# A change to a kernel

A Trainium2 kernel in Tile for eight cores. Each change is traced through the code before it is run; then its result is given, and at the end why.

## The inputs

From the reference program:

~~~python
kernel_name = 'mk_seq_preln_d1_jaxref_r8_a2981b'
_drawn_inputs = setup_float32
def setup_float32(seed: int=0):
    np.random.seed(seed)
    _w = jnp.asarray
    def _L0_attn_setup():
        import jax, jax.numpy as jnp
        import numpy as np
        D_K, D_MODEL, NUM_HEADS = (64, 128, 16)
        def _xavier(key, shape):
            fan_in, fan_out = (shape[-2], shape[-1])
            limit = float(np.sqrt(6.0 / (fan_in + fan_out)))
            return jax.random.uniform(key, shape, jnp.float32, -limit, limit)
        key = jax.random.key(0)
        kx, kq, kk, kv, ko = jax.random.split(key, 5)
        x = jax.random.normal(kx, (2, 256, D_MODEL), dtype=jnp.float32)
        w_q = _xavier(kq, (NUM_HEADS, D_MODEL, D_K))
        w_k = _xavier(kk, (NUM_HEADS, D_MODEL, D_K))
        w_v = _xavier(kv, (NUM_HEADS, D_MODEL, D_K))
        w_o = _xavier(ko, (NUM_HEADS * D_K, D_MODEL))
        return {'x': x, 'w_q': w_q, 'w_k': w_k, 'w_v': w_v, 'w_o': w_o}
    _L0_attn_in = _L0_attn_setup()
    def _L0_ffn_setup():
        import math
        import jax, jax.numpy as jnp
        import numpy as np
        B, S, D, F, E = (8, 256, 128, 512, 8)
        CAPACITY_FACTOR = 1.0
        key = jax.random.key(0)
        k1, k2, k3, k4 = jax.random.split(key, 4)
        x = jax.random.normal(k1, (B, S, D), dtype=jnp.float32)
        Wr = jax.random.normal(k2, (D, E), dtype=jnp.float32) * (1.0 / math.sqrt(D))
        W1 = jax.random.normal(k3, (E, D, F), dtype=jnp.float32) * (1.0 / math.sqrt(D))
        W2 = jax.random.normal(k4, (E, F, D), dtype=jnp.float32) * (1.0 / math.sqrt(F))
        return {'x': x, 'Wr': Wr, 'W1': W1, 'W2': W2}
    _L0_ffn_in = _L0_ffn_setup()
    _d = {'L0_attn_x': _L0_attn_in['x'], 'L0_attn_w_q': _L0_attn_in['w_q'], 'L0_attn_w_k': _L0_attn_in['w_k'], 'L0_attn_w_v': _L0_attn_in['w_v'], 'L0_attn_w_o': _L0_attn_in['w_o'], 'L0_ffn_Wr': _L0_ffn_in['Wr'], 'L0_ffn_W1': _L0_ffn_in['W1'], 'L0_ffn_W2': _L0_ffn_in['W2']}
    _x0 = _d['L0_attn_x']
    _d['L0_attn_x'] = jax.random.normal(jax.random.fold_in(jax.random.key(0), 1), (4, 1024, 128), dtype=_x0.dtype)
    del _x0
    return _d
def setup_float32(seed=0):
    import zlib
    import numpy as np
    out = dict(_drawn_inputs(seed))
    spreads = {}
    factors = {}
    for name, (base, spread) in spreads.items():
        noise = np.random.default_rng([zlib.crc32(name.encode()), seed]).standard_normal(out[name].shape)
        drawn = base * np.exp(spread * noise) if base else spread * noise
        out[name] = jnp.asarray(drawn.astype(out[name].dtype))
    for name, factor in factors.items():
        out[name] = (out[name] * factor).astype(out[name].dtype)
    return out
def setup_inputs():
    return {k: jnp.asarray(v).astype(jnp.bfloat16) for k, v in setup_float32(0).items()}
~~~

## The kernel

This version passes the check below.

~~~python
import contextlib
import ml_dtypes
import numpy as np
import concourse.bass as bass
import concourse.tile as tile
from concourse import mybir
from concourse.libnrt import (
    PhysicalAddress,
    get_dma_mask_from_physical,
    logical_to_physical_core_id,
)
F32 = mybir.dt.float32
BF16 = mybir.dt.bfloat16
U32 = mybir.dt.uint32
ACTF = mybir.ActivationFunctionType
ALU = mybir.AluOpType
AX = mybir.AxisListType
POOL = mybir.EngineType.Pool
CHIP = [list(range(8))]
E_N = 8
S_BUFS, M_BUFS = 5, 3
CAP = 512.0
EPS = 1e-5
def input_shard_spec():
    return {"L0_attn_x": (("core_a", "core_b"), None, None)}
def route(arm, target_rank):
    rank = arm.logical % 8
    lg = arm.logical - rank + target_rank
    pd = logical_to_physical_core_id(lg, arm.node_id_4, trn_type="TRN2")
    pa = PhysicalAddress.from_phys(pd)
    mask = get_dma_mask_from_physical(arm.pa.phys, pd)
    return pa, mask
class Clocks:
    def __init__(self, m, s):
        self.pe = self.dve = self.act = 0
        self.m, self.s = [0] * m, [0] * s
        self.mi = self.si = self.none = 0
        self.exps_left = 64
        self.use_s = False
    def slot_free(self, kind):
        m = self.m[self.mi % len(self.m)]
        if kind == "any" and self.exps_left == 0:
            return min(m, self.s[self.si % len(self.s)])
        return m
    def do_task(self, start, cost, kind):
        self.pe = start + cost
        self.use_s = (
            kind == "any" and self.exps_left == 0
            and self.s[self.si % len(self.s)] < self.m[self.mi % len(self.m)]
        )
    def pick(self):
        if self.exps_left == 0 and self.act + 480 < self.dve + 598:
            return "act"
        return "dve"
    def evac(self, eng, cost):
        t = max(getattr(self, eng), self.pe + 200) + cost
        setattr(self, eng, t)
        if self.use_s:
            self.s[self.si % len(self.s)] = t + 150
            self.si += 1
        else:
            self.m[self.mi % len(self.m)] = t + 150
            self.mi += 1
        return t + 150
    def qk_start(self, ready, k):
        n = len(self.s)
        f = [self.s[(self.si + i) % n] for i in range(4)]
        return max(self.pe, ready, f[0], f[1], max(f[2], f[3]) - 380 if k > 1 else 0)
    def do_qk(self, start, k):
        n = len(self.s)
        t = start + 110
        ends = []
        for _ in range(k):
            f = [(self.si + i) % n for i in range(2)]
            t = max(t, self.s[f[0]], self.s[f[1]]) + 264
            for k in f:
                self.act = max(self.act, t + 200) + 478
                self.s[k] = self.act + 150
            self.si += 2
            ends.append(self.act + 150)
            self.exps_left -= 1
        self.pe = t + 110
        return ends
def popcount(x):
    return bin(x).count("1")
def kernel(tc, ins, outs):
    nc = tc.nc
    x_in = ins["L0_attn_x"]
    wq_in, wk_in, wv_in = ins["L0_attn_w_q"], ins["L0_attn_w_k"], ins["L0_attn_w_v"]
    wo_in = ins["L0_attn_w_o"]
    wr_in, w1_in, w2_in = ins["L0_ffn_Wr"], ins["L0_ffn_W1"], ins["L0_ffn_W2"]
    out = outs[0]
    with (
        tc.sbuf_pool(name="const", bufs=1) as cp,
        tc.sbuf_pool(name="work", bufs=2) as wp,
        tc.psum_pool(name="psS", bufs=S_BUFS) as psS,
        tc.psum_pool(name="psM", bufs=M_BUFS) as psM,
    ):
        xt = cp.tile([128, 8, 128], BF16, name="xt")
        for hf, eng in ((0, nc.sync), (1, nc.scalar)):
            eng.dma_start(
                out=xt[:, 4 * hf:4 * hf + 4, :],
                in_=x_in[0, 512 * hf:512 * hf + 512, :].rearrange("(p j) d -> p j d", j=4),
            )
        nc.scalar.preload_act_table_set("natural_log_exp_and_others")
        spid = nc.sync.partition_id()
        spar = spid % 2
        wk = cp.tile([128, 8, 64], BF16, name="wk")
        wq = cp.tile([128, 8, 64], BF16, name="wq")
        wv = cp.tile([128, 8, 64], BF16, name="wv")
        for t, src in ((wk, wk_in), (wq, wq_in), (wv, wv_in)):
            nc.sync.dma_start(out=t[:], in_=src[bass.ds(spar * 8, 8), :, :].rearrange("h d k -> d h k"))
        wo = cp.tile([128, 4, 128], BF16, name="wo")
        nc.sync.dma_start(out=wo[:], in_=wo_in[bass.ds(spar * 512, 512), :].rearrange("(g p) d -> p g d", p=128))
        tri = np.repeat(np.tril(np.ones((8, 8), np.float32), -1), 4, axis=1)
        tri = nc.inline_tensor(np.repeat(tri[:, :, None], 128, axis=2).astype(ml_dtypes.bfloat16), name="tri8")
        prevb = cp.tile([32, 128], BF16, name="prevb")
        nc.sync.dma_start(out=prevb[:], in_=tri[bass.ds(spid, 1), :, :].rearrange("o r m -> (o r) m"))
        wr = cp.tile([128, 8], BF16, name="wr")
        nc.sync.dma_start(out=wr[:], in_=wr_in[:, :])
        w1 = cp.tile([128, E_N, 512], BF16, name="w1")
        w2 = cp.tile([128, E_N, 4, 128], BF16, name="w2")
        for g in range(2):
            es = slice(4 * g, 4 * g + 4)
            nc.sync.dma_start(out=w1[:, es], in_=w1_in[es, :, :].rearrange("e d f -> d e f"))
            nc.sync.dma_start(out=w2[:, es], in_=w2_in[es, :, :].rearrange("e (p t) d -> p e t d", t=4))
        w1v = w1[:].rearrange("d e (p t) -> d e t p", t=4)
        ppar = nc.gpsimd.partition_id() % 2
        ident = cp.tile([128, 128], BF16, name="ident")
        nc.gpsimd.memset(ident[:], 1.0)
        nc.gpsimd.affine_select(
            out=ident[:], in_=ident[:], compare_op=ALU.is_equal, fill=0.0, base=0,
            pattern=[[-1, 128]], channel_multiplier=1,
        )
        vaug = [cp.tile([128, 8, 2, 65], BF16, name=f"vaug{i}") for i in range(4)]
        for v in vaug:
            nc.gpsimd.memset(v[:, :, :, 64:65], 1.0)
        lst = cp.tile([128, 128], BF16, name="lst")
        nc.gpsimd.memset(lst[:], 1.0)
        nc.gpsimd.affine_select(
            out=lst[:], in_=lst[:], compare_op=ALU.is_gt, fill=0.0, base=0,
            pattern=[[1, 128]], channel_multiplier=-1,
        )
        iota8 = cp.tile([128, 8], U32, name="iota8")
        nc.gpsimd.iota(iota8[:], pattern=[[1, 8]], base=0, channel_multiplier=0, allow_small_or_imprecise_dtypes=True)
        epst = cp.tile([128, 1], F32, name="epst")
        nc.vector.memset(epst[:], EPS)
        sel = cp.tile([128, 4, 128], BF16, name="sel")
        nc.vector.memset(sel[:], 0.0)
        for j in range(4):
            nc.vector.memset(sel[:, j, j:j + 1], 1.0)
        sim = Clocks(M_BUFS, S_BUFS)
        psend = cp.tile([128, 4, 128], BF16, name="psend")
        precv = cp.tile([128, 4, 128], BF16, name="precv")
        cnt_send = cp.tile([4, 8], BF16, name="cnt_send")
        cnt_recv = cp.tile([32, 8], BF16, name="cnt_recv")
        osend = cp.tile([128, 4, 128], BF16, name="osend")
        orecvA = cp.tile([128, 8, 3, 128], BF16, name="orecvA")
        orecvB = cp.tile([128, 8, 1, 128], BF16, name="orecvB")
        nc.gpsimd.memset(orecvA[:], 0.0)
        nc.gpsimd.memset(orecvB[:], 0.0)
        def mslot(shape, dt, name):
            if sim.use_s:
                t = psS.tile([128, 4, 128], F32, name="S", tag="S")
                return t[:] if len(shape) == 3 and shape[1] == 4 else t[:, :shape[1], :]
            return psM.tile(shape, dt, name=name, tag="M")[:]
        xn = cp.tile([128, 8, 128], BF16, name="xn")
        xnT = [cp.tile([128, 512], BF16, name=f"xnT{i}") for i in range(2)]
        base = [cp.tile([128, 2, 128], F32, name=f"base{j}") for j in range(4)]
        lnt = []
        for hf in range(2):
            lnt.append([
                cp.tile(shp, F32, name=f"ln{hf}{i}") for i, shp in enumerate(([128, 4, 6], [128, 4, 2], [128, 4], [128, 4], [128, 4]))
            ])
        def ln1_stats(hf, js):
            st = lnt[hf][0]
            for j in js:
                nc.vector.bn_stats(st[:, j, :], xt[:, 4 * hf + j, :])
        def ln1_rstd(hf):
            st, mv, lnv, rstd, nb = lnt[hf]
            for j in range(4):
                nc.vector.bn_aggr(mv[:, j, :], st[:, j, :])
            nc.scalar.activation(lnv[:], mv[:, :, 1], ACTF.Ln, bias=epst[:])
            nc.scalar.activation(rstd[:], lnv[:], ACTF.Exp, scale=-0.5)
        def ln1_norm(hf, js):
            st, mv, lnv, rstd, nb = lnt[hf]
            if js[0] == 0:
                nc.vector.scalar_tensor_tensor(nb[:], mv[:, :, 0], -1.0, rstd[:], op0=ALU.mult, op1=ALU.mult)
                nc.scalar.activation(
                    xn[:, 4 * hf + 3, :], xt[:, 4 * hf + 3, :], ACTF.Identity, bias=nb[:, 3:4], scale=rstd[:, 3:4]
                )
            for j in js:
                b = 4 * hf + j
                nc.vector.tensor_scalar(
                    xn[:, b, :], xt[:, b, :], mv[:, j, 0:1], rstd[:, j:j + 1], op0=ALU.subtract, op1=ALU.mult
                )
        def ln1_tp(hf):
            tp = mslot([128, 4, 128], BF16, "tp")
            for j in range(4):
                nc.tensor.transpose(tp[:, j, :], xn[:, 4 * hf + j, :], ident[:])
            nc.vector.tensor_copy(xnT[hf][:].rearrange("d (j p) -> d j p", j=4), tp)
        def ln1_base():
          for j in range(4):
            for hf in range(2):
                nc.gpsimd.tensor_tensor(base[j][:, hf], xt[:, 4 * hf + j], xn[:, 4 * hf + j], op=ALU.add)
        warm = cp.tile([128, 256], BF16, name="warm")
        nc.vector.memset(warm[:], 0.0)
        KT = [[cp.tile([128, 512], BF16, name=f"KT{i}_{c}") for c in range(2)] for i in range(4)]
        QT = [cp.tile([128, 2, 512], BF16, name=f"QT{i}") for i in range(4)]
        QL = [cp.tile([128, 2, 128], BF16, name=f"QL{i}") for i in range(4)]
        def hpw(w, hp):
            return w[:, 2 * hp:2 * hp + 2, :].rearrange("d h k -> d (h k)")
        def evac(eng, dst, src):
            if eng == "act":
                nc.scalar.copy(dst, src)
            else:
                nc.vector.tensor_copy(dst, src)
        def proj_kq(w, hp, dst, hf, eng="dve"):
            ps = mslot([128, 512], F32, "pj")
            nc.tensor.matmul(ps, lhsT=hpw(w, hp), rhs=xnT[hf][:], start=True, stop=True)
            evac(eng, dst, ps)
        def proj_v(hp, hf, eng="dve"):
            ps = mslot([128, 4, 128], F32, "pv")
            for j in range(4):
                nc.tensor.matmul(
                    ps[:, j, :], lhsT=xnT[hf][:, 128 * j:128 * j + 128], rhs=hpw(wv, hp), start=True, stop=True
                )
            evac(eng, vaug[hp][:, 4 * hf:4 * hf + 4, :, 0:64], ps.rearrange("p j (h k) -> p j h k", h=2))
        def last_q(hp):
            nc.gpsimd.tensor_copy(QL[hp][:, 0, :], QT[hp][:, bass.ds(ppar, 1), 384:512].rearrange("p o c -> p (o c)"))
            nc.gpsimd.tensor_copy(QL[hp][:, 1, :], QT[hp][:, bass.ds(1 - ppar, 1), 384:512].rearrange("p o c -> p (o c)"))
        rdy = {}
        def proj_task(hp, parts):
            for kind, hf in parts:
                yield 0, 264
                if kind == "k":
                    proj_kq(wk, hp, KT[hp][hf][:], hf)
                elif kind == "q":
                    proj_kq(wq, hp, QT[hp][:, hf, :], hf)
                else:
                    proj_v(hp, hf)
                rdy[kind, hp, hf] = sim.evac("dve", 598)
                if kind == "q" and ("q", hp, 1 - hf) in rdy:
                    last_q(hp)
        zb = [cp.tile([128, 512], BF16, name=f"zb{i}") for i in range(8)]
        rcs = cp.tile([128, 8, 8], F32, name="rcs")
        def qcols(hp, qb):
            if qb % 4 == 3:
                return QL[hp][:, qb // 4, :]
            return QT[hp][:, qb // 4, 128 * (qb % 4):128 * (qb % 4) + 128]
        def qk(hp, qb, kh):
            q = qcols(hp, qb)
            p = wp.tile([128, 2, 4, 128], BF16, name="P", tag="P", bufs=12)
            s = [psS.tile([128, 4, 128], F32, name="S", tag="S") for _ in range(2)]
            for k in range(4):
                for i in range(2):
                    nc.tensor.matmul(
                        s[i][:, k, :], lhsT=KT[hp][kh][64 * i:64 * i + 64, 128 * k:128 * k + 128],
                        rhs=q[64 * i:64 * i + 64, :], start=True, stop=True,
                    )
            for i in range(2):
                nc.scalar.activation(p[:, i], s[i][:], ACTF.Exp, scale=0.125)
            return p
        def pv_mms(o, hp, kh, p):
            for i in range(2):
                for k in range(4):
                    nc.tensor.matmul(
                        o[:, i, :], lhsT=p[:, i, k, :], rhs=vaug[hp][:, 4 * kh + k, i, :],
                        start=(kh == 0 and i == 0 and k == 0), stop=(kh == 1 and k == 3), skip_group_check=True,
                    )
        def pv_norm(o, hp, qb):
            rc = rcs[:, qb, 2 * hp:2 * hp + 2]
            nc.vector.reciprocal(rc, o[:, :, 64])
            nc.vector.tensor_tensor(
                zb[qb][:, 128 * hp:128 * hp + 128].rearrange("p (i k) -> p i k", i=2),
                o[:, :, 0:64], rc[:, :, None].to_broadcast([128, 2, 64]), op=ALU.mult,
            )
        part = [cp.tile([128, 2, 128], F32, name=f"part{j}") for j in range(3)]
        OH = cp.tile([128, 4, 8], BF16, name="OH")
        prob = cp.tile([128, 4], F32, name="prob")
        hres = cp.tile([128, 4, 128], F32, name="hres")
        hpre = cp.tile([128, 4, 128], F32, name="hpre")
        ysb = cp.tile([128, 4, 128], F32, name="ysb")
        zrdy = {}
        zT3 = cp.tile([128, 4, 128], BF16, name="zT3")
        def z_last(hps):
            yield max(zrdy[3]), 66 * len(hps)
            tp = mslot([128, 4, 128], BF16, "ztp")
            for g in hps:
                nc.tensor.transpose(tp[:, g, :], zb[3][:, 128 * g:128 * g + 128], ident[:])
            nc.vector.tensor_copy(zT3[:, hps[0]:hps[-1] + 1, :], tp[:, hps[0]:hps[-1] + 1, :])
            r = sim.evac("dve", 68 + 66 * len(hps))
            if hps[-1] < 3:
                return
            yield r, 264
            a = mslot([128, 128], F32, "attn")
            for g in range(4):
                nc.tensor.matmul(a, lhsT=zT3[:, g, :], rhs=wo[:, g, :], start=(g == 0), stop=(g == 3))
            nc.vector.tensor_tensor(hres[:, 3, :], a, hpre[:, 3, :], op=ALU.add)
            last_own(sim.evac("dve", 200))
        def z_attn(qb, then=None):
            yield max(zrdy[qb]), 264
            tp = mslot([128, 4, 128], BF16, "ztp")
            for g in range(4):
                nc.tensor.transpose(tp[:, g, :], zb[qb][:, 128 * g:128 * g + 128], ident[:])
            zT = wp.tile([128, 4, 128], BF16, name="zT")
            nc.vector.tensor_copy(zT[:], tp)
            r = sim.evac("dve", 331)
            yield r, 264
            a = mslot([128, 128], F32, "attn")
            for g in range(4):
                nc.tensor.matmul(a, lhsT=zT[:, g, :], rhs=wo[:, g, :], start=(g == 0), stop=(g == 3))
            j, hf = qb % 4, qb // 4
            if j < 3:
                nc.vector.tensor_copy(part[j][:, hf, :], a)
            else:
                nc.vector.tensor_copy(psend[:, 3, :], a)
            r = sim.evac("dve", 200)
            if then is not None:
                then(r)
        def moe(j, hready):
            if j < 3:
                nc.vector.tensor_tensor(hres[:, j, :], hpre[:, j, :], precv[:, j, :], op=ALU.add)
            h = hres[:, j, :]
            st = wp.tile([128, 6], F32, name="st2")
            mv = wp.tile([128, 2], F32, name="mv2")
            nc.vector.bn_stats(st[:], h)
            nc.vector.bn_aggr(mv[:], st[:])
            lnv = wp.tile([128, 1], F32, name="lnv2")
            rstd = wp.tile([128, 1], F32, name="rstd2")
            nc.scalar.activation(lnv[:], mv[:, 1:2], ACTF.Ln, bias=epst[:])
            nc.scalar.activation(rstd[:], lnv[:], ACTF.Exp, scale=-0.5)
            h2 = wp.tile([128, 128], BF16, name="h2")
            sim.act += 290 if sim.exps_left else 0
            nc.vector.tensor_scalar(h2[:], h, mv[:, 0:1], rstd[:], op0=ALU.subtract, op1=ALU.mult)
            yield hready + 2000, 66
            tp = mslot([128, 128], BF16, "h2tp")
            nc.tensor.transpose(tp, h2[:], ident[:])
            h2T = wp.tile([128, 128], BF16, name="h2T", bufs=3)
            nc.vector.tensor_copy(h2T[:], tp)
            hT_ready = sim.evac("dve", 130)
            yield hT_ready, 30
            lg = mslot([128, 8], F32, "lg")
            nc.tensor.matmul(lg, lhsT=h2T[:], rhs=wr[:], start=True, stop=True)
            lgs = wp.tile([128, 8], F32, name="lgs")
            nc.vector.tensor_copy(lgs[:], lg)
            sim.evac("dve", 75)
            mx = wp.tile([128, 8], F32, name="mx")
            nc.vector.max(mx[:], lgs[:])
            mi = wp.tile([128, 8], U32, name="mi")
            nc.vector.max_index(mi[:], mx[:], lgs[:])
            nc.vector.tensor_tensor(
                OH[:, j, :], iota8[:], mi[:, 0:1].to_broadcast([128, 8]), op=ALU.is_equal
            )
            ohf = wp.tile([128, 8], F32, name="ohf", bufs=3)
            nc.gpsimd.tensor_copy(ohf[:], OH[:, j, :])
            nmx = wp.tile([128, 1], F32, name="nmx")
            nc.vector.tensor_scalar(nmx[:], mx[:, 0:1], -1.0, None, op0=ALU.mult)
            ex = wp.tile([128, 8], F32, name="ex")
            se = wp.tile([128, 1], F32, name="se")
            nc.scalar.activation(ex[:], lgs[:], ACTF.Exp, bias=nmx[:], accum_out=se[:])
            sim.dve += 400
            sim.act += 290
            rdy["oh"] = sim.dve + 150
            nc.vector.reciprocal(prob[:, j:j + 1], se[:])
            nc.vector.tensor_scalar(OHp[:, j, :], ohf[:], prob[:, j:j + 1], None, op0=ALU.mult)
            if j == 3:
                rdy["oh3"] = sim.dve
                add(23, ranks())
                sim.dve += 530 * len(deferred)
                rdy["flush"] = True
            add(30 + j, experts(j, h2T, hT_ready, ohf))
        def window():
            return sim.exps_left == 0 and "oh3" not in rdy
        def experts(j, h2T, hT_ready, ohf):
            hs, hsr = {}, {}
            def up(e):
                ps = mslot([128, 4, 128], F32, "hT")
                for t in range(4):
                    nc.tensor.matmul(ps[:, t, :], lhsT=w1v[:, e, t, :], rhs=h2T[:], start=True, stop=True)
                hs[e] = wp.tile([128, 4, 128], BF16, name="hs", tag="hs", bufs=18)
                eng = "act" if window() else sim.pick()
                if eng == "act":
                    nc.scalar.activation(hs[e][:], ps, ACTF.Relu)
                else:
                    nc.vector.tensor_scalar(hs[e][:], ps, 0.0, None, op0=ALU.max)
                hsr[e] = sim.evac(eng, 598 if eng == "dve" else 480)
            def select(y, e):
                acc = ysb[:, j, :]
                for i in range(2):
                    if e + i == 0:
                        nc.vector.tensor_scalar(acc, y[:, 0, :], ohf[:, 0:1], None, op0=ALU.mult)
                    else:
                        nc.vector.scalar_tensor_tensor(
                            acc, y[:, i, :], ohf[:, e + i:e + i + 1], acc, op0=ALU.mult, op1=ALU.add
                        )
            held = []
            def down(e):
                hold = window()
                if hold and held:
                    y = held.pop()
                elif hold:
                    full = mslot([128, 4, 128], F32, "y")
                    y = full[:, 0:2, :]
                    held.append(full[:, 2:4, :])
                    sim.evac("none", 4000)
                else:
                    y = mslot([128, 2, 128], F32, "y")
                for i in range(2):
                    for t in range(4):
                        nc.tensor.matmul(
                            y[:, i, :], lhsT=hs[e + i][:, t, :], rhs=w2[:, e + i, t, :],
                            start=(t == 0), stop=(t == 3),
                        )
                if hold:
                    deferred.append(lambda: select(y, e))
                else:
                    select(y, e)
                    sim.evac("dve", 526)
            order = ["u0", "u1", "u2", "d0", "u3", "u4", "d2", "u5", "u6", "d4", "u7", "d6"]
            for o in order:
                e = int(o[1])
                if o[0] == "u":
                    yield hT_ready, 264, "any"
                    up(e)
                else:
                    yield hsr[e + 1], 528, "any"
                    down(e)
        deferred = []
        cf = cp.tile([128, 4], F32, name="cf")
        OHp = cp.tile([128, 4, 8], F32, name="OHp")
        def ranks():
            bc = lambda ap, n: ap[:, None, :].to_broadcast([ap.shape[0], n, 8])
            yield rdy["oh"], 30
            cps = mslot([128, 8], F32, "cps")
            for j in range(4):
                nc.tensor.matmul(cps, lhsT=sel[:, j, :], rhs=OH[:, j, :], start=(j == 0), stop=(j == 3))
            nc.vector.tensor_copy(cnt_send[:], cps[0:4, :])
            r = sim.evac("dve", 73)
            exchange_counts()
            while deferred:
                deferred.pop(0)()
            yield 0, 120
            rk = mslot([128, 4, 8], F32, "rk")
            for j in range(4):
                nc.tensor.matmul(
                    rk, lhsT=lst[:], rhs=bc(OH[:, j, :], 4), start=(j == 0), stop=False, skip_group_check=True
                )
                if j < 3:
                    nc.tensor.matmul(
                        rk[:, j + 1:4, :], lhsT=ident[:], rhs=bc(OH[:, j, :], 3 - j),
                        start=False, stop=False, skip_group_check=True,
                    )
            sim.evac("none", 3500)
            yield r + 1800, 150
            nc.tensor.matmul(
                rk, lhsT=prevb[:], rhs=bc(cnt_recv[:], 4), start=False, stop=True, skip_group_check=True
            )
            kp = cp.tile([128, 4, 8], F32, name="kp")
            nc.vector.scalar_tensor_tensor(kp[:], rk, CAP, OHp[:], op0=ALU.is_lt, op1=ALU.mult)
            nc.vector.tensor_reduce(cf[:], kp[:], axis=AX.X, op=ALU.add)
            for j in range(3):
                nc.vector.scalar_tensor_tensor(
                    osend[:, j, :], ysb[:, j, :], cf[:, j:j + 1], hres[:, j, :], op0=ALU.mult, op1=ALU.add
                )
            gather(0)
            sim.dve = max(sim.dve, sim.pe + 200) + 1100
        PA = 4
        with tc.collective(
            replica_groups=CHIP,
            shared_outs=[precv[:], cnt_recv[:], orecvA[:], orecvB[:]],
            sems=PA + 3,
        ) as cc:
            s_cnt, s_outA, s_outB = cc.sems[PA:PA + 3]
            def send_pair(j):
                n = None
                for arm in tc.SwitchCoreId([POOL], n=256):
                    rank = arm.logical % 8
                    pa, mask = route(arm, rank ^ 1)
                    n = popcount(mask) if n is None else n
                    assert n == popcount(mask)
                    cc.remote_dma(
                        precv[:, j, :], psend[:, j, :], remote_sem=cc.sems[j],
                        pid=pa.pnc, routing_id=pa.rid, dma_engine_mask=mask,
                    )
                cc.wait_inc(cc.sems[j], n, acquire=[precv[:]])
            def exchange_counts():
                inc = cc.remote_dma_broadcast_einops(
                    cnt_recv[:], cnt_send[:], remote_sem=s_cnt, repeat="R p f -> S (R p) f"
                )
                cc.wait_inc(s_cnt, inc, acquire=[cnt_recv[:]])
            ov = out[:, :, :].rearrange("b s d -> (b s) d").rearrange("(r p j) d -> p r j d", r=8, j=4)
            parts = [(slice(0, 3), orecvA, s_outA), (slice(3, 4), orecvB, s_outB)]
            def gather(g):
                js, rv, sem = parts[g]
                for arm in tc.SwitchCoreId([POOL], n=256):
                    rank = arm.logical % 8
                    if rank == 0:
                        cnt = 0
                        for r in range(1, 8):
                            lg = arm.logical + r
                            ps_ = logical_to_physical_core_id(lg, arm.node_id_4, trn_type="TRN2")
                            cnt += popcount(get_dma_mask_from_physical(ps_, arm.pa.phys))
                        cc.wait_inc(sem, cnt, acquire=[rv[:]])
                    else:
                        pa, mask = route(arm, 0)
                        cc.remote_dma(
                            rv[:, rank], osend[:, js, :], remote_sem=sem,
                            pid=pa.pnc, routing_id=pa.rid, dma_engine_mask=mask,
                        )
                nc.scalar.dma_start(out=ov[:, 0, js], in_=osend[:, js, :])
                nc.sync.dma_start(out=ov[:, 1:8, js], in_=rv[:, 1:8])
            tasks = []
            def add(prio, gen):
                try:
                    tasks.append([prio, gen, next(gen)])
                except StopIteration:
                    pass
                tasks.sort(key=lambda t: t[0])
            def pair_done(j):
                def go(r):
                    o = lambda t, r: t[:, bass.ds(r, 1), :].rearrange("p o d -> p (o d)")
                    nc.gpsimd.tensor_copy(psend[:, j, :], o(part[j], 1 - ppar))
                    nc.gpsimd.tensor_tensor(hpre[:, j, :], o(part[j], ppar), o(base[j], ppar), op=ALU.add)
                    send_pair(j)
                    add(22, moe(j, r + 1500))
                return go
            def last_pre(r):
                send_pair(3)
                nc.gpsimd.tensor_tensor(
                    hpre[:, 3, :], base[3][:, bass.ds(ppar, 1), :].rearrange("p o d -> p (o d)"), precv[:, 3, :],
                    op=ALU.add,
                )
            def last_own(r):
                add(25, moe(3, r))
            then = {4: pair_done(0), 5: pair_done(1), 6: pair_done(2), 7: last_pre}
            units = [(0, 0, 0), (0, 1, 0), (0, 2, 0), (0, 0, 1), (0, 1, 1), (0, 2, 1), (0, 4, 0), (0, 4, 1)]
            seq = [(1, (0, 4, 1)), (2, (0, 4)), (3, (0, 4)), (2, (1,)), (3, (1,))]
            seq += [(hp, (5,)) for hp in range(4)] + [(hp, (2,)) for hp in range(1, 4)]
            seq += [(hp, (qb,)) for qb in (6, 7, 3) for hp in range(4)]
            for hp, qbs in seq:
                for qb in qbs:
                    units += [(hp, qb, 0), (hp, qb, 1)]
            P, eprev = {}, {}
            with tc.manual_schedule(engines={mybir.EngineType.PE, mybir.EngineType.DVE}):
                wps = psS.tile([128, 4, 128], F32, name="S", tag="S")
                for _ in range(16):
                    nc.tensor.matmul(
                        wps[:, 0:2, :].rearrange("p a b -> p (a b)"), lhsT=warm[:, 0:128], rhs=warm[:],
                        start=True, stop=True,
                    )
                ln1_stats(0, range(4))
                ln1_rstd(0)
                ln1_stats(1, range(3))
                ln1_norm(0, range(3))
                ln1_stats(1, [3])
                ln1_rstd(1)
                ln1_tp(0)
                proj_kq(wq, 0, QT[0][:, 0, :], 0, "act")
                ln1_norm(1, [0])
                proj_kq(wk, 0, KT[0][0][:], 0, "dve")
                rdy["k", 0, 0] = rdy["q", 0, 0] = 0
                ln1_norm(1, [1, 2])
                ends = sim.do_qk(0, 1)
                for u, e in zip(units[:1], ends):
                    P[u] = qk(*u)
                    eprev[u] = e
                ln1_tp(1)
                sim.pe += 220
                sim.mi += 4
            ln1_base()
            stack = contextlib.ExitStack()
            stack.enter_context(tc.manual_schedule(engines={mybir.EngineType.PE}))
            if True:
                pend = []
                def unit_ready(u):
                    hp, qb, kh = u
                    k = [("k", hp, kh)] + [("q", hp, h) for h in ((0, 1) if qb % 4 == 3 else (qb // 4,))]
                    return max(rdy[x] if x in rdy else 1e12 for x in k)
                def pv_ready(hp):
                    return max(rdy.get(("v", hp, h), 1e12) for h in range(2))
                def pv_task(hp, qb, ready):
                    p0, p1 = P.pop((hp, qb, 0)), P.pop((hp, qb, 1))
                    last = (hp, qb) == (3, 3)
                    if last:
                        yield ready[0], 264
                        o = mslot([128, 2, 65], F32, "O")
                        pv_mms(o, hp, 0, p0)
                        sim.evac("none", 1000)
                        yield ready[1], 264
                        pv_mms(o, hp, 1, p1)
                        pv_norm(o, hp, qb)
                        r = max(sim.dve, sim.pe + 200) + 290
                        sim.dve = r
                        zrdy[qb].append(r + 150)
                    else:
                        yield max(ready[1], pv_ready(hp)), 528
                        o = mslot([128, 2, 65], F32, "O")
                        pv_mms(o, hp, 0, p0)
                        pv_mms(o, hp, 1, p1)
                        pv_norm(o, hp, qb)
                        zrdy.setdefault(qb, []).append(sim.evac("dve", 290))
                    n = len(zrdy[qb])
                    if qb == 3:
                        if n == 3:
                            add(7, z_last([0, 1, 2]))
                        elif n == 4:
                            add(7, z_last([3]))
                    elif n == 4:
                        add(10 if qb == 7 else 20, z_attn(qb, then.get(qb)))
                sim.dve = sim.pe + 500
                add(5, proj_task(0, [("k", 1), ("q", 1)]))
                add(5.1, proj_task(1, [("k", 0), ("q", 0)]))
                add(5.2, proj_task(0, [("v", 0), ("v", 1)]))
                add(5.3, proj_task(1, [("k", 1), ("q", 1), ("v", 0), ("v", 1)]))
                for hp in range(2, 4):
                    add(5.4 + 2 * (hp - 2), proj_task(hp, [("k", 0), ("q", 0), ("k", 1), ("q", 1)]))
                    add(8 + 0.1 * hp, proj_task(hp, [("v", 0), ("v", 1)]))
                ui = 1
                while ui < len(units) or tasks or pend:
                    for it in list(pend):
                        if pv_ready(it[0]) < 1e12:
                            pend.remove(it)
                            add(7 if it[1] == 3 else 8, pv_task(*it))
                    best = None
                    if ui < len(units):
                        grp = units[ui:ui + 2]
                        st = sim.qk_start(max(unit_ready(u) for u in grp), len(grp))
                        if st < 1e11:
                            best = (st, None)
                    if best is None or best[0] > sim.pe + 40:
                        for t in tasks:
                            r0 = t[2][0]() if callable(t[2][0]) else t[2][0]
                            st = max(sim.pe, r0, sim.slot_free(t[2][2] if len(t[2]) > 2 else "m"))
                            if best is None or (best[0] > sim.pe + 40 and st < best[0] - 40):
                                best = (st, t)
                    st, t = best
                    if t is None:
                        ends = sim.do_qk(st, len(grp))
                        for u, e in zip(grp, ends):
                            P[u] = qk(*u)
                            eprev[u] = e
                            if u[2] == 1:
                                pend.append((u[0], u[1], (eprev[u[0], u[1], 0], e)))
                        ui += len(grp)
                        if ui == len(units):
                            stack.close()
                    else:
                        hi = tc.high_priority() if t[0] in (7, 10, 23, 24, 25) else contextlib.nullcontext()
                        sim.do_task(st, t[2][1], t[2][2] if len(t[2]) > 2 else "m")
                        with hi:
                            try:
                                t[2] = next(t[1])
                            except StopIteration:
                                tasks.remove(t)
            nc.vector.scalar_tensor_tensor(
                osend[:, 3, :], ysb[:, 3, :], cf[:, 3:4], hres[:, 3, :], op0=ALU.mult, op1=ALU.add
            )
            gather(1)
~~~

## The check

Each version is built for the chip and then run in the instruction-level simulator with its race detector on. The run must end, and the outputs must be finite and agree with the reference within bounds. A version can fail by a data race, a semaphore race, a deadlock, NaN or inf, wrong values, a read of memory that it has not written, or a refusal by the build. The simulator fills memory that was never written with NaN and refuses most reads of bytes that still belong to an earlier tile. Tile gives a tile its slot at its first write; tiles of one tag take their slots in the order in which the code first writes them, while other ready work may be reordered; a deadlock over slots is found when the kernel is built.

## Change 1, to the kernel above

~~~diff
--- before.py
+++ after.py
@@ -19,6 +19,7 @@
 CHIP = [list(range(8))]
 E_N = 8
 S_BUFS, M_BUFS = 5, 3
+SLACK = 300
 CAP = 512.0
 EPS = 1e-5
 def input_shard_spec():
@@ -38,6 +39,8 @@
         self.exps_left = 64
         self.use_s = False
     def slot_free(self, kind):
+        if kind is None:
+            return 0
         m = self.m[self.mi % len(self.m)]
         if kind == "any" and self.exps_left == 0:
             return min(m, self.s[self.si % len(self.s)])
@@ -52,16 +55,22 @@
         if self.exps_left == 0 and self.act + 480 < self.dve + 598:
             return "act"
         return "dve"
-    def evac(self, eng, cost):
+    def hold(self):
+        if self.use_s:
+            ref = (self.s, self.si % len(self.s))
+            self.si += 1
+        else:
+            ref = (self.m, self.mi % len(self.m))
+            self.mi += 1
+        ref[0][ref[1]] = 1e9
+        return ref
+    def release(self, ref, eng, cost):
         t = max(getattr(self, eng), self.pe + 200) + cost
         setattr(self, eng, t)
-        if self.use_s:
-            self.s[self.si % len(self.s)] = t + 150
-            self.si += 1
-        else:
-            self.m[self.mi % len(self.m)] = t + 150
-            self.mi += 1
+        ref[0][ref[1]] = t + 150
         return t + 150
+    def evac(self, eng, cost):
+        return self.release(self.hold(), eng, cost)
     def qk_start(self, ready, k):
         n = len(self.s)
         f = [self.s[(self.si + i) % n] for i in range(4)]
@@ -395,28 +404,34 @@
                             acc, y[:, i, :], ohf[:, e + i:e + i + 1], acc, op0=ALU.mult, op1=ALU.add
                         )
             held = []
-            def down(e):
-                hold = window()
-                if hold and held:
-                    y = held.pop()
-                elif hold:
-                    full = mslot([128, 4, 128], F32, "y")
-                    y = full[:, 0:2, :]
-                    held.append(full[:, 2:4, :])
-                    sim.evac("none", 4000)
-                else:
-                    y = mslot([128, 2, 128], F32, "y")
-                for i in range(2):
-                    for t in range(4):
-                        nc.tensor.matmul(
-                            y[:, i, :], lhsT=hs[e + i][:, t, :], rhs=w2[:, e + i, t, :],
-                            start=(t == 0), stop=(t == 3),
-                        )
-                if hold:
-                    deferred.append(lambda: select(y, e))
-                else:
-                    select(y, e)
-                    sim.evac("dve", 526)
+            def down(e, i):
+                if i == 0:
+                    hold = window()
+                    if hold and held:
+                        y, ref = held.pop()
+                    elif hold:
+                        ref = sim.hold()
+                        full = mslot([128, 4, 128], F32, "y")
+                        y = full[:, 0:2, :]
+                        held.append((full[:, 2:4, :], ref))
+                    else:
+                        ref = sim.hold()
+                        y = mslot([128, 2, 128], F32, "y")
+                    cur[:] = [y, ref, hold]
+                y, ref, hold = cur
+                for t in range(4):
+                    nc.tensor.matmul(
+                        y[:, i, :], lhsT=hs[e + i][:, t, :], rhs=w2[:, e + i, t, :],
+                        start=(t == 0), stop=(t == 3),
+                    )
+                if i == 1:
+                    if hold:
+                        deferred.append(lambda: select(y, e))
+                        ref[0][ref[1]] = sim.pe + 4000
+                    else:
+                        select(y, e)
+                        sim.release(ref, "dve", 526)
+            cur = []
             order = ["u0", "u1", "u2", "d0", "u3", "u4", "d2", "u5", "u6", "d4", "u7", "d6"]
             for o in order:
                 e = int(o[1])
@@ -424,8 +439,10 @@
                     yield hT_ready, 264, "any"
                     up(e)
                 else:
-                    yield hsr[e + 1], 528, "any"
-                    down(e)
+                    yield hsr[e], 264, "any"
+                    down(e, 0)
+                    yield hsr[e + 1], 264, None
+                    down(e, 1)
         deferred = []
         cf = cp.tile([128, 4], F32, name="cf")
         OHp = cp.tile([128, 4, 8], F32, name="OHp")
@@ -581,25 +598,14 @@
                     return max(rdy.get(("v", hp, h), 1e12) for h in range(2))
                 def pv_task(hp, qb, ready):
                     p0, p1 = P.pop((hp, qb, 0)), P.pop((hp, qb, 1))
-                    last = (hp, qb) == (3, 3)
-                    if last:
-                        yield ready[0], 264
-                        o = mslot([128, 2, 65], F32, "O")
-                        pv_mms(o, hp, 0, p0)
-                        sim.evac("none", 1000)
-                        yield ready[1], 264
-                        pv_mms(o, hp, 1, p1)
-                        pv_norm(o, hp, qb)
-                        r = max(sim.dve, sim.pe + 200) + 290
-                        sim.dve = r
-                        zrdy[qb].append(r + 150)
-                    else:
-                        yield max(ready[1], pv_ready(hp)), 528
-                        o = mslot([128, 2, 65], F32, "O")
-                        pv_mms(o, hp, 0, p0)
-                        pv_mms(o, hp, 1, p1)
-                        pv_norm(o, hp, qb)
-                        zrdy.setdefault(qb, []).append(sim.evac("dve", 290))
+                    yield max(ready[0], pv_ready(hp)), 264
+                    ref = sim.hold()
+                    o = mslot([128, 2, 65], F32, "O")
+                    pv_mms(o, hp, 0, p0)
+                    yield ready[1], 264, None
+                    pv_mms(o, hp, 1, p1)
+                    pv_norm(o, hp, qb)
+                    zrdy.setdefault(qb, []).append(sim.release(ref, "dve", 290))
                     n = len(zrdy[qb])
                     if qb == 3:
                         if n == 3:
@@ -629,9 +635,12 @@
                         if st < 1e11:
                             best = (st, None)
                     if best is None or best[0] > sim.pe + 40:
+                        lim = best[0] + SLACK if best else 1e12
                         for t in tasks:
                             r0 = t[2][0]() if callable(t[2][0]) else t[2][0]
                             st = max(sim.pe, r0, sim.slot_free(t[2][2] if len(t[2]) > 2 else "m"))
+                            if st + t[2][1] > lim:
+                                continue
                             if best is None or (best[0] > sim.pe + 40 and st < best[0] - 40):
                                 best = (st, t)
                     st, t = best
~~~

### Trace

**Step 1. Hunks in order.**
- `SLACK = 300`: a Python constant for the emission model.
- `slot_free`: returns 0 for kind `None`.
- `Clocks.evac` becomes `hold` (advances `mi` or `si`, marks the slot 1e9) plus `release`. Model only.
- `down(e)` becomes `down(e, i)`: tags "M" or "S", the `held` and `deferred` lists, and a new `cur`.
- The experts loop has two yields per down, 264 each, the second of kind `None`.
- `pv_task`: one path in two halves, tile `O` of tag "M" kept open across a yield.
- Chooser: a `lim` filter.

No semaphore, DMA, SBUF tile or collective changes.

**Step 2. `hold` and `release` against `mslot`.** Could the model and the real tag differ? `do_task` sets `self.use_s` before `next(t[1])`. In `pv_task` and `down(e, 0)`, `sim.hold()` is followed at once by `mslot`, which reads the same `use_s`. `hold` does not alter it. For kind `m`, `use_s` is False, so `O` lies in M. For kind `None` it is False and no `mslot` follows. Old `evac` equals `release(hold())`: the 1e9 mark is overwritten on the same slot. The old arithmetic is kept.

**Step 3. An open `O` tile and a fourth M tile.** Under manual PE order a deadlock would need four M tiles emitted with the first still open. Take m = [0,0,0], mi = 0. The pv first half gives m[0] = 1e9, mi = 1. Two more tasks take slots 1 and 2, so mi = 3. Then `slot_free("m")` reads m[0] = 1e9. The open pv's second half has kind `None`, hence st = max(pe, ready[1]), which is finite. A 1e9 task can only be chosen if no finite one exists, since `st < best[0] - 40` replaces it. An open half always supplies that finite one, or a QK group does. The second half needs `p1`, whose QK and exp were emitted before: `pend.append` runs only at `u[2] == 1`, after both `P[u] = qk(*u)`. With several pv halves open each has its own finite second half. The fourth tile is not emitted before the first closes.

**Step 4. Accumulation in `O`.** The first half starts with `start=(kh == 0 and i == 0 and k == 0)`; later matmuls lack it. Work emitted between the halves opens other tiles, and two live tiles never share a bank. The Trainium skill says a `first_mm` clears bits only in the 2 KiB bank and quadrants written. So bits of `O` survive the gap. The group for i=1 finds its bits clear on columns 65–129 and overwrites, then accumulates. The second half has `stop` at kh=1, k=3. `pv_norm` follows the second half in the trace and depends on it.

**Step 5. `pv_task` readiness.** The old last path did not wait on `pv_ready`; the new one does, harmlessly, because `pend` admits only items with `pv_ready` below 1e12. `zrdy.setdefault` covers qb 3. For qb=3, n counts 1..4 as before; n==3 adds `z_last([0,1,2])`. Two pv tasks of one qb may finish out of order, for instance hp 3 before hp 2. Then `z_last([0, 1, 2])` at n==3 could read an unwritten `zb[3]` column block. Both carry priority 7; the older has smaller `ready` values and stands earlier in the stable-sorted list. hp 2's `ready[1]` precedes hp 3's `ready[1]` by at least two units' exps (about 1900 ns), so its second half goes first when both wait. Even then the tile dependency would see code order only, so this rests on the clock; the margin is wide.

**Step 6. The `lim` filter.** Could tasks starve, or P tiles (12 buffers) pile up? A task replaces a QK group only with `st < best[0] - 40`. Every cost is now at most 264. Then st + 264 < best + 224 < best + 300, so `continue` never removes a task that would have won. Without a group, `lim` is 1e12. pv tasks start no later than before, so P slots free at similar times. The filter is inert.

**Step 7. `down` in two halves, ordinary case.** d0: `yield hsr[0]`, then `cur` gets [y, ref, False]; four matmuls t=0..3 fill y[:, 0]. Second half: y[:, 1], then `select(y, 0)`, `release`. d6 likewise with hs[6], hs[7]; order "u7" precedes "d6", so both keys exist. In d0, hsr[1] exists since u1 was emitted. Each half is a whole start/stop group; the second `start` clears bits but not data, so y[:, 0] stays. `cur` is per `experts` generator, assigned before the loop. The lambda closes over locals of one call, so it does not see later values.

**Step 8. hs lifetimes.** Each generator keeps at most about three hs tiles live; four generators give twelve of 18. Splitting the down lengthens hs[e+1] slightly. No trouble.

**Step 9. Window downs and the flush.** `hold` is now taken at i=0 while `deferred.append` happens at i=1. `ranks` empties `deferred` once: `while deferred: deferred.pop(0)()`. Could an append land after it? That needs moe(3)'s logits task (sets `oh3`) and then the first part of `ranks` between the two halves. `rdy["oh"]` is at least pe + 200 + 75 + 400 + 150 = pe + 825 after the logits. The open half waits on `hsr[e+1]`, with ACT at 480 per up, and is 264 long with no slot needed. It would normally begin within that 825, unless higher-priority experts fill it with about three ready tasks. If it did not, a select would be lost and `ysb` would miss two experts. Possible, but the margin is against it; exact timing cannot be settled from the page.

**Step 10. Held slots.** Old code charged `evac("none", 4000)`, whose `none` clock accumulates; the new one writes `sim.pe + 4000` for each. So the model frees held slots earlier, while in the order of emission they stay until the flush. A deadlock needs all three M slots (or five S) held and another tile of that tag emitted before the flush. One full tile serves two downs. The window, from last QK to logits of j=3, is near 5–6 µs, giving about three held tiles at 4.2 µs of PE per expert set, and `use_s` spreads them over S and M. The round-robin head check blocks earlier than reality. Not likely.

**Step 11. Ordering of selects.** After `oh3`, a down with hold False selects at once; if d0 of that j is still deferred, its later `tensor_scalar` would overwrite. A down, now two tasks of 264, could fit into the 825 gap, needing a free slot and a ready first half. This stays a timing risk, only slightly changed.

**Step 12. Weighing.** No certain fault found. The riskiest new access is the late `deferred.append`, guarded by the 825 ns before `ranks` and the slot-free kind `None`. The slot of the open `O` tile is marked as taken in the model by `ref[0][ref[1]] = 1e9`. Expected is a pass; the main alternative is wrong values from a lost or overwritten select, then a slot deadlock.

Verdict before the run: it passes the check (chance of passing: 70 in 100).

### Result

The version passed the check.

## Why change 1 passed

A near version read memory that it had not written, or went out of bounds:

~~~text
concourse.bass_interp.WorkerFailure: Worker process crashed during simulation: 1 (exit code 1), 2 (exit code 1), 4 (exit code 1), 5 (exit code 1), 6 (exit code 1), 7 (exit code 1), 8 (exit code 1)
Worker 1 raised RuntimeError: Attempt to read data for sbuf tensor ysb_216 (id: 81) accessed memory that's uninitialized
(The other workers' errors are in this exception's `raised`, and on stderr.)
~~~

From that version to this one:

~~~diff
--- before.py
+++ after.py
@@ -20,5 +20,5 @@
 E_N = 8
 S_BUFS, M_BUFS = 5, 3
-SLACK = 150
+SLACK = 300
 CAP = 512.0
 EPS = 1e-5
~~~

The `lim` filter could most easily have broken it, because it can reorder what is emitted. `ranks()`, added at priority 23, reads `ysb[:, j, :]` for j = 0..2 into `osend`. No line makes that read wait for `experts` (priority 30 + j) to have emitted its first write. Selects before and after the flush depend on emission order in the same way.

With `SLACK = 300` the filter is inert. After the splits every task costs at most 264. A task that beats a QK group has `st < best[0] - 40`, so st + 264 < best + 224, below best + 300. Once no QK group is ready or left, `lim` is 1e12.

With 150 the filter binds for costs above 190. A 264 task must start by best − 114, so fewer such tasks fit ahead of each QK group, and expert work can move out of the QK phase into the tail. The message names `ysb_216` read uninitialized, but not the instruction. Likely readers are `osend` in `ranks()` before some j's `d0`, or an immediate `d2` select ahead of its deferred `d0`, or after a `d0` whose append came too late for the flush. This rule comes from the code; the near run differs in SLACK alone. The order is protected by the clock model, not by a dependency.

On a chip. No chip run of this version is shown, and a pass in the simulator leaves that open.

The trace in hindsight. Step 6 decided it: the filter is inert at 300. Step 11 names the wrong fault in "its later `tensor_scalar` would overwrite": with `d0` still deferred, the immediate `d2` select reads `acc` before any write, so the uninitialized read comes first. Step 9 is false for `d0` in "`ysb` would miss two experts": if the lost select is `d0`, which holds the only plain write, the next select of that j reads unwritten `ysb`. Step 12 therefore names the wrong main alternative, wrong values, where the near version failed by an uninitialized read. Step 10 is false in "the model frees held slots earlier" as a general claim. A second down on the same tile sets `sim.pe + 4000` again: with tasks ending at 1000 and 3000 the old mark is 5350 (`none` clock at 0), the new 7000. Its 5–6 µs window was a guess. The trace left out the `osend` read for j = 0..2 against the experts' progress. The pass settles the doubts of steps 9 to 11 for this emission order only; no run with a SLACK other than 150 and 300 is shown.

To carry over. When a clock model picks the order in which tasks are emitted, compare a new filter's threshold with the largest task cost. Then check each read of a shared accumulator, here `ysb`, for a line other than the clock that puts its first write earlier.
